# A change to a kernel

A Trainium2 kernel in raw Bass. Each change is traced through the code before it is run; then its result is given, and at the end why.

## The inputs

From the reference program:

~~~python
kernel_name = 'mk_adaln_d1_jaxref_r4_51b11c'
_drawn_inputs = setup_inputs
def setup_inputs(seed: int=0):
    np.random.seed(seed)
    _w = jnp.asarray
    def _L0_attn_setup():
        import jax, jax.numpy as jnp
        import numpy as np
        EMBED_DIM = 256
        NUM_HEADS = 16
        HEAD_DIM = EMBED_DIM // NUM_HEADS
        key = jax.random.key(seed)
        k1, k2, k3, k4 = jax.random.split(key, 4)
        B, S, D = (2, 512, EMBED_DIM)
        x = jax.random.normal(k1, (B, S, D), dtype=jnp.float32)
        xpos = jax.random.randint(k2, (B, S), 0, 512, dtype=jnp.int32)
        qkv_w = jax.random.normal(k3, (3 * D, D), dtype=jnp.float32) * D ** (-0.5)
        proj_w = jax.random.normal(k4, (D, D), dtype=jnp.float32) * D ** (-0.5)
        proj_b = jnp.zeros((D,), dtype=jnp.float32)
        return {'x': x, 'xpos': xpos, 'qkv_w': qkv_w, 'proj_w': proj_w, 'proj_b': proj_b}
    _L0_attn_in = _L0_attn_setup()
    def _L0_ffn_setup():
        import jax, jax.numpy as jnp
        import numpy as np
        B, T, D, H, R, N = (16, 256, 256, 64, 64, 8)
        key = jax.random.key(seed)
        ks = jax.random.split(key, 8)
        s = lambda k, shape, fan: jax.random.normal(k, shape, jnp.float32) / np.sqrt(fan)
        return {'x': jax.random.normal(ks[0], (B, T, D), jnp.float32), 'W_base': s(ks[1], (D, D), D), 'b_base': jnp.zeros((D,), jnp.float32), 'W_enc': s(ks[2], (N, D, H), D), 'b_enc': jnp.zeros((N, H), jnp.float32), 'W_dec': s(ks[3], (N, H, D), H), 'b_dec': jnp.zeros((N, D), jnp.float32), 'W_down': s(ks[4], (N, D, R), D), 'b_down': jnp.zeros((N, R), jnp.float32), 'W_up': s(ks[5], (N, R, D), R), 'b_up': jnp.zeros((N, D), jnp.float32), 'connected_idx': jnp.arange(N, dtype=jnp.int32)}
    _L0_ffn_in = _L0_ffn_setup()
    _L0_c = _w((lambda *s: np.random.randn(*s).astype(np.float32) * 0.05)(4, 256))
    _L0_wmod = _w((lambda *s: np.random.randn(*s).astype(np.float32) * 0.05)(256, 6 * 256) * 256 ** (-0.5))
    _d = {'L0_attn_x': _L0_attn_in['x'], 'L0_attn_xpos': _L0_attn_in['xpos'], 'L0_attn_qkv_w': _L0_attn_in['qkv_w'], 'L0_attn_proj_w': _L0_attn_in['proj_w'], 'L0_attn_proj_b': _L0_attn_in['proj_b'], 'L0_ffn_W_base': _L0_ffn_in['W_base'], 'L0_ffn_b_base': _L0_ffn_in['b_base'], 'L0_ffn_W_enc': _L0_ffn_in['W_enc'], 'L0_ffn_b_enc': _L0_ffn_in['b_enc'], 'L0_ffn_W_dec': _L0_ffn_in['W_dec'], 'L0_ffn_b_dec': _L0_ffn_in['b_dec'], 'L0_ffn_W_down': _L0_ffn_in['W_down'], 'L0_ffn_b_down': _L0_ffn_in['b_down'], 'L0_ffn_W_up': _L0_ffn_in['W_up'], 'L0_ffn_b_up': _L0_ffn_in['b_up'], 'L0_ffn_connected_idx': _L0_ffn_in['connected_idx'], 'L0_c': _L0_c, 'L0_wmod': _L0_wmod}
    _x0 = _d['L0_attn_x']
    _d['L0_attn_x'] = jax.random.normal(jax.random.fold_in(jax.random.key(seed), 1), (4, 1024, 256), dtype=_x0.dtype)
    del _x0
    return _d
def setup_inputs(seed=0):
    import zlib
    import numpy as np
    out = dict(_drawn_inputs(seed))
    spreads = {'L0_attn_proj_b': (0.0, 0.565),
     'L0_ffn_b_base': (0.0, 0.316),
     'L0_ffn_b_enc': (0.0, 0.1),
     'L0_ffn_b_dec': (0.0, 0.1),
     'L0_ffn_b_down': (0.0, 0.472),
     'L0_ffn_b_up': (0.0, 0.343)}
    factors = {'L0_attn_qkv_w': 2.818, 'L0_attn_proj_w': 2.766}
    for name, (base, spread) in spreads.items():
        noise = np.random.default_rng([zlib.crc32(name.encode()), seed]).standard_normal(out[name].shape)
        drawn = base * np.exp(spread * noise) if base else spread * noise
        out[name] = jnp.asarray(drawn.astype(out[name].dtype))
    for name, factor in factors.items():
        out[name] = (out[name] * factor).astype(out[name].dtype)
    return out
~~~

## The kernel

This version passes the check below. Parts that the changes do not touch are left out, as marked.

~~~python
from contextlib import ExitStack
import concourse.bass as bass
from concourse import mybir
F = mybir.dt.float32
R = mybir.dt.float32r
I32 = mybir.dt.int32
U32 = mybir.dt.uint32
ACT = mybir.ActivationFunctionType
ALU = mybir.AluOpType
AX = mybir.AxisListType
NB, T, D = 4, 1024, 256
NH, HD = 16, 16
NE, H = 8, 64
QC = 48
QM = QC + 2
NEB = 3
LA = 3
MD = 1
MV = 1
MJ = 2
UB = 64
EPS = 1e-5
class Queue:
    def __init__(self, sem):
        self.sem, self.n, self.ops = sem, 0, []
    def do(self, fn, *after, inc=True):
        self.n += inc
        self.ops.append((after, fn, self.sem if inc else None))
        return (self.sem, self.n)
    def emit(self, eng):
        seen = {}
        for after, fn, sem in self.ops:
            for s, n in after:
                if seen.get(id(s), 0) < n:
                    eng.wait_ge(s, n)
                    seen[id(s)] = n
            ins = fn(eng)
            if sem is not None:
                ins.then_inc(sem, 1)
class Landing:
    def __init__(self, sem):
        self.sem, self.n = sem, 0
    def ev(self):
        return (self.sem, self.n)
def adaln_block(nc, x, wqkvT, wpT, pb, wbase, bbase, wenc, benc, bencc, wdec, wdecT, bdecT,
                wdown, bdown, wup, bup, cidx, cT, wmod, consts, out):
    ctx = ExitStack()
    with ctx:
        def sb(name, shape, dt=F):
            return ctx.enter_context(nc.sbuf_tensor(name, shape, dt))
        def sem(name):
            return ctx.enter_context(nc.semaphore(name))
        pM = ctx.enter_context(nc.psum_tensor("pM", [128, 2, 512], F))
        pE = ctx.enter_context(nc.psum_tensor("pE", [128, NEB, 512], F))
        pO = ctx.enter_context(nc.psum_tensor("pO", [128, 512], F))
        pX = ctx.enter_context(nc.psum_tensor("pX", [128, 5 - NEB, 512], F))
        modd = nc.dram_tensor("modd", [NB, 6 * D], F, kind="Internal").ap()
        QO = sb("QO", [128, 2, 4, T], R)
        KO = sb("KO", [128, 2, 4, T], R)
        V = sb("V", [128, 2, 8, NH, HD + 1])
        P = sb("P", [128, 2, 4, 512])
# ... lines 62 to 65 left out
        xin = sb("xin", [128, 2, D])
# ... lines 67 to 69 left out
        X = sb("X", [128, 8, D + 2])
# ... lines 71 to 82 left out
        wug = sb("wug", [H + 1, D])
        bbr = sb("bbr", [H + 1, D])
        bc = sb("bc", [128, 4, D])
# ... lines 86 to 93 left out
        mv1 = sb("mv1", [128, 2, 2])
        rs1 = sb("rs1", [128, 2, 2])
# ... lines 96 to 102 left out
        mh = sb("mh", [128, 16], R)
        mT = sb("mT", [32, 2, 128])
        rec = sb("rec", [128, 4, 4])
        junk = sb("junk", [128, 258])
# ... lines 107 to 125 left out
        seli = sb("seli", [1, 1], I32)
        ident = cst[:, 0:128]
        bmask = cst[:, 128:130]
        iota8 = cst[0:1, 130:138]
        wmod_s = Hb[:, 0:6, :].rearrange("p a b -> p (a b)").rearrange("p (c n) -> p c n", c=2)
        wdT_s = Hb[:, 6:8, :]
        AT = Hb[:, 0:4, :].rearrange("p a b -> p (a b)").rearrange("p (c n) -> p c n", c=2)
        gt = Atok[0:NB, 0:4, :].rearrange("p (a b) n -> p a b n", a=2)
        modr = X[0:NB, :, :].rearrange("p a b -> p (a b)")
        pe, act, dve, pool = (Queue(sem(n)) for n in ("s_pe", "s_act", "s_dve", "s_pool"))
        sp = Queue(None)
        places = {}
        def dma(place, dst, src, *after, q=None):
            if place not in places:
                places[place] = Landing(sem("d_" + place))
            p = places[place]
            p.n += 16
            (q or sp).do(lambda e: e.dma_start(dst, src).then_inc(p.sem, 16), *after, inc=False)
            return p.ev()
        class Bank:
            def __init__(self, t):
                self.t, self.ev, self.held, self.at = t, None, False, 0
            def free(self, ev):
                self.ev, self.held = ev, False
        banks = [Bank(pX[:, i, :]) for i in range(5 - NEB)]
        spare = [Bank(pM[:, i, :]) for i in range(2)] + [Bank(pE[:, i, :]) for i in range(NEB)]
        turn = [0]
        use = {"banks": banks + spare}
        def grab():
            bk = min((x for x in use["banks"] if not x.held), key=lambda x: x.at)
            turn[0] += 1
            bk.held, bk.at = True, turn[0]
            return bk
        def mm(outp, lhsT, rhs, *after, start=True, stop=True, inc=True, skip=False):
            return pe.do(lambda e: e.matmul(outp, lhsT, rhs, start=start, stop=stop,
                                            skip_group_check=skip), *after, inc=inc)
        def tr(outp, in_, idn, *after, inc=True):
            return pe.do(lambda e: e.transpose(outp, in_, idn), *after, inc=inc)
        ev_cst = dma("cst", cst[:, :], consts)
        ev_cT = dma("cT", cT_s[:, :, :], cT.rearrange("(c p) b -> p c b", p=128))
        x_tiles = x.rearrange("b (t p) d -> b p t d", p=128)
        ev_xin = dma("xin", xin[:, :, :], x_tiles[0, :, 0:2, :])
        ev_wmod = dma("wmod", wmod_s, wmod.rearrange("(c p) n -> p c n", p=128))
        ev_wqkv = dma("wqkv", wqkv_s[:, :, :], wqkvT.rearrange("(c p) n -> p c n", p=128))
        def load_ffn_weights():
            evs = [
                dma("w0", wd[:, :, 0:D], wdec.rearrange("(c p) n -> p c n", p=128)),
                dma("w1", wdT_s, wdecT.rearrange("(c p) n -> p c n", p=128)),
                dma("w2", bec[:, :], bencc),
                dma("w3", bdT[:, :, :], bdecT.rearrange("(c p) n -> p c n", p=128)),
                dma("w4", wp_s[:, :, :], wpT.rearrange("(c p) n -> p c n", p=128)),
                dma("w5", wb_s[:, :, :], wbase.rearrange("(c p) n -> p c n", p=128)),
                dma("w6", wenc_s[:, :, :], wenc.rearrange("(c p) n -> p c n", p=128)),
                dma("w7", pbb[:, :], pb.to_broadcast([128, D])),
                dma("w8", nbe[:, :], benc.to_broadcast([128, 512])),
                dma("w9", bbr[H:H + 1, :], bbase),
                dma("w10", conni[:, :], cidx),
            ]
            return evs
# ... lines 185 to 213 left out
        for k, o in ((0, 512), (1, 1280)):
            a = dve.do(lambda e, k=k, o=o: e.tensor_scalar(gt[:, k, 0, :], modr[:, o:o + 256], 0.0, 2.0,
                                                           ALU.is_ge, ALU.mult), mod_ev[2])
            a = dve.do(lambda e, k=k, o=o: e.scalar_tensor_tensor(
                out=gt[:, k, 1, :], in0=modr[:, o:o + 256], scalar=-1.0, in1=modr[:, o:o + 256],
                op0=ALU.mult, op1=ALU.max))
            a = dve.do(lambda e, k=k: e.tensor_scalar(gt[:, k, 1, :], gt[:, k, 1, :], 0.25, None, ALU.max), a)
            evg.append(dve.do(lambda e, k=k, o=o: e.scalar_tensor_tensor(
                out=modr[:, o:o + 256], in0=gt[:, k, 0, :], scalar=-1.0, in1=gt[:, k, 1, :],
                op0=ALU.add, op1=ALU.mult), a))
        ev_modd = dma("modd", modd, modr[:, 0:6 * D], evc, evb, *evg)
        bk0 = grab()
        for k in range(4):
            evt = tr(bk0.t[:, NB * k:NB * k + NB], modr[:, 128 * k:128 * k + 128], ident[0:NB, 0:NB],
                     evc, ev_cst, inc=k == 3)
        ev_modT = dve.do(lambda e: e.tensor_copy(modT[:, :, :].rearrange("p a b -> p (a b)"), bk0.t[:, 0:16]), evt)
        bk0.free(ev_modT)
        last = {"P": [ev_kone] * 2, "M": None, "pO": ev_po,
                "hilo_in": None, "xin": ev_xin}
        def after(*evs):
            return [e for e in evs if e is not None]
        h1_ready = [[None] * 4 for _ in range(NB)]
        h1_read = [None]
        xin_free = [None]
        def ln1_load(b, k):
            def f():
                if (b, k) != (0, 0):
                    last["xin"] = dma("xin", xin[:, :, :], x_tiles[b, :, 2 * k:2 * k + 2, :],
                                      *after(xin_free[0]))
            return f
        def ln1_stats(b, k):
            def f():
                for t in range(2):
                    a = dve.do(lambda e, t=t: e.bn_stats(st1[:, t, :], xin[:, t, :]), last["xin"])
                for t in range(2):
                    a = dve.do(lambda e, t=t: e.bn_aggr(mv1[:, t, :], st1[:, t, :]), a)
                a = pool.do(lambda e: e.tensor_scalar(rs1[:, 0, :], mv1[:, :, 1], EPS, None, ALU.add), a, ev_pone)
                a = pool.do(lambda e: e.tensor_tensor(rs1[:, 1, :], rs1[:, 0, :], nh[:, 0:2], ALU.pow), a)
                last["rs1"] = a
            return f
        def ln1_norm(b, k):
            def f():
                for t in range(2):
                    a = dve.do(lambda e, t=t: e.tensor_scalar(xin[:, t, :], xin[:, t, :], mv1[:, t, 0:1],
                                                              rs1[:, 1, t:t + 1], ALU.subtract, ALU.mult),
                               last["rs1"])
                last["xn"] = a
            return f
        def ln1_turn(b, k):
            def f():
                bk = grab()
                for c in range(2):
                    for t in range(2):
                        a = tr(bk.t[:, 256 * c + 128 * t:256 * c + 128 * t + 128],
                               xin[:, t, 128 * c:128 * c + 128], ident, last["xn"], *after(bk.ev),
                               inc=c == 1 and t == 1)
                xin_free[0] = a
                for c in range(2):
                    g = act.do(lambda e, c=c: e.activation(
                        h1T[:, c, 256 * k:256 * k + 256], bk.t[:, 256 * c:256 * c + 256], ACT.Identity,
                        bias=modT[:, c, b:b + 1], scale=modT[:, 2 + c, b:b + 1]),
                        *after(a, ev_modT, h1_read[0]))
                bk.free(g)
                h1_ready[b][k] = g
            return f
        oct_ready = {}
        moving = []
        def move(n):
            for _ in range(n):
                while moving:
                    try:
                        next(moving[0])
                        break
                    except StopIteration:
                        moving.pop(0)
        e_done = {}
        def qk_group(b, o, w, half):
            def f():
                bk = grab()
                r0 = 256 * w + 128 * o
                for c in range(2):
                    a = mm(bk.t[:, :], wqkv_s[:, c, r0:r0 + 128], h1T[:, c, 512 * half:512 * half + 512],
                           ev_wqkv, *after(bk.ev), h1_ready[b][2 * half + 1], start=c == 0, stop=c == 1,
                           inc=c == 1)
                    if c == 0:
                        yield
                h1_read[0] = a
                cs = slice(512 * half, 512 * half + 512)
                sc = 0.25 if w == 0 else 1.0
                a = act.do(lambda e: e.activation(hi[:, cs], bk.t[:, :], ACT.Copy, scale=sc),
                           *after(a, last["hilo_in"]))
                a = dve.do(lambda e: e.scalar_tensor_tensor(out=lo[:, cs], in0=bk.t[:, :], scalar=sc,
                                                            in1=hi[:, cs].bitcast(F), op0=ALU.mult,
                                                            op1=ALU.subtract), a)
                bk.free(a)
                if half == 1:
                    slot = (2 * b + o) % 2
                    dst = KO if w else QO
                    parts = (hi, lo, hi) if w else (hi, hi, lo)
                    n = 2 * b + o
                    evs = after(a, ev_kone, e_done.get(n - 2))
                    def copies():
                        for h in range(8):
                            for r in range(3):
                                p0 = 64 * (h % 2) + 16 * r
                                ev = dma(f"op{w}{slot}", dst[p0:p0 + 16, slot, h // 2, :].bitcast(F),
                                         parts[r][16 * h:16 * h + 16, :].bitcast(F), *evs)
                                if h == 7 and r == 2:
                                    last["hilo_in"] = ev
                                    oct_ready[(n, w)] = ev
                                yield
                    moving.append(copies())
            return f
        v_ready = {}
        pv_done = {}
        def v_group(b, k):
            def f():
                bk = grab()
                for t in range(2):
                    for c in range(2):
                        tt = 2 * k + t
                        a = mm(bk.t[:, 256 * t:256 * t + 256], h1T[:, c, 128 * tt:128 * tt + 128],
                               wqkv_s[:, c, 512:768], ev_wqkv, *after(bk.ev), h1_ready[b][k],
                               start=c == 0, stop=c == 1, inc=c == 1 and t == 1)
                    if t == 0:
                        yield
                h1_read[0] = a
                a = act.do(lambda e: e.activation(V[:, b % 2, 2 * k:2 * k + 2, :, 0:HD],
                                                  bk.t[:, :].rearrange("p (t h e) -> p t h e", t=2, e=HD), ACT.Copy),
                           *after(a, pv_done.get(b - 2)))
                bk.free(a)
                v_ready[(b, k)] = a
            return f
# ... lines 347 to 349 left out
        def operand(buf, gi, j, rows, sl):
            base = 64 * (j % 2)
            return buf[base:base + rows, (gi // 2) % 2, 2 * (gi % 2) + j // 2, sl]
        def m_tile(i):
            hq, k = divmod(i, 32)
            gi, c = divmod(hq, 2)
            k, kh = divmod(k, 2)
            j, qb = divmod(k, 4)
# ... lines 358 to 360 left out
            a = mm(pM[:, s, :], operand(QO, gi, j, QC, slice(q0, q0 + 128)),
                   operand(KO, gi, j, QC, slice(512 * kh, 512 * kh + 512)), *after(last["M"][s]),
                   oct_ready[(n, 0)], oct_ready[(n, 1)])
            g = dve.do(lambda e: e.tensor_reduce(mx[:, hq % 2, k:k + 1, kh], pM[:, s, :], AX.X, ALU.max,
                                                 negate=True), *after(a, mx_free[hq % 2]))
            last["M"][s] = g
            if i % 32 == 31:
                v = mx[:, hq % 2, :, :]
                a = dve.do(lambda e: e.tensor_tensor(mxc[:, :], v[:, :, 0], v[:, :, 1], ALU.min), g)
                a = dve.do(lambda e: e.tensor_copy(mh[:, :], mxc[:, :]), a)
                dve.do(lambda e: e.tensor_copy(mhl[:, hq % 2, 0:16], mh[:, :].bitcast(F)), a)
                m_last[hq] = dve.do(lambda e: e.tensor_tensor(mhl[:, hq % 2, 16:32], mxc[:, :],
                                                              mh[:, :].bitcast(F), ALU.subtract), a)
                mx_free[hq % 2] = m_last[hq]
        def m_turn(hq):
            bk = grab()
            gi, c = divmod(hq, 2)
            a = tr(bk.t[0:32, 0:128], mhl[:, hq % 2, :], ident, m_last[hq], *after(bk.ev))
            mx_free[hq % 2] = a
            a = act.do(lambda e: e.activation(mT[:, hq % 2, :], bk.t[0:32, 0:128], ACT.Copy),
                       *after(a, m_rows.get(hq - 2)))
            bk.free(a)
            for r in range(2):
                for j in range(4):
                    p0 = 64 * (j % 2) + QC + r
                    dst = QO[p0:p0 + 1, (gi // 2) % 2, 2 * (gi % 2) + j // 2, 512 * c:512 * c + 512]
                    ev = dma(f"m{hq % 2}", dst.rearrange("p (a b) -> p a b", a=4).bitcast(F),
                             mT[16 * r + 4 * j:16 * r + 4 * j + 4, hq % 2, :], a, q=act)
            m_rows[hq] = ev
        e_count = [0]
        exp_ev = {}
        def e_tile(U, j):
            gi, u = divmod(U, 16)
            c, kb = divmod(u, 8)
            s = e_count[0] % NEB
            e_count[0] += 1
            a = mm(pE[:, s, :], operand(KO, gi, j, QM, slice(128 * kb, 128 * kb + 128)),
                   operand(QO, gi, j, QM, slice(512 * c, 512 * c + 512)),
                   *after(m_rows[2 * gi + c], last["E"][s], oct_ready[(gi // 2, 0)], oct_ready[(gi // 2, 1)]))
            e_done[gi // 2] = a
            g = act.do(lambda e: e.activation(P[:, U % 2, j, :], pE[:, s, :], ACT.Exp),
                       *after(a, last["P"][U % 2]))
            last["E"][s] = g
            exp_ev[U] = g
        def pv(U):
# ... lines 406 to 408 left out
            for j in range(4):
                h = 4 * (gi % 4) + j
                a = mm(pO[32 * j:32 * j + HD + 1, :], V[:, b % 2, kb, h, :], P[:, U % 2, j, :],
                       *after(exp_ev[U], v_ready[(b, kb // 2)], ev_vone, last["pO"] if kb == 0 else None),
                       start=kb == 0, stop=kb == 7, inc=j == 3)
            last["P"][U % 2] = a
            pv_done[b] = a
            if kb == 7:
                a = act.do(lambda e: e.activation(osb[:, :], pO[:, :], ACT.Copy), *after(a, last.get("osb")))
                last["pO"] = a
                last["osb_in"] = a
        at_ev = {}
        def o_turn(U):
            bk = grab()
            gi, u = divmod(U, 16)
            c, b, g = u // 8, gi // 4, gi % 4
            for k in range(4):
                a = tr(bk.t[:, 128 * k:128 * k + 128], osb[:, 128 * k:128 * k + 128], ident,
                       last["osb_in"], *after(bk.ev), inc=k == 3)
            last["osb"] = a
            v = bk.t[:, :].rearrange("p (k j e) -> p k j e", k=4, j=4)
# ... lines 430 to 436 left out
        st = {}
        def at_turn(b, k):
            def f():
                bk = grab()
                c, th = k // 2, k % 2
                for t in range(4):
                    a = tr(bk.t[:, 128 * t:128 * t + 128], Atok[:, 4 * th + t, 128 * c:128 * c + 128], ident,
                           last["Atok"], *after(bk.ev), inc=t == 3)
                at_ev[(b, k)] = a
                a = act.do(lambda e: e.activation(AT[:, c, 512 * th:512 * th + 512], bk.t[:, :], ACT.Copy),
                           *after(a, st.get("Hread"), st.get("setup")))
                bk.free(a)
                st["AT"] = a
            return f
        def prep(b):
            def f():
                for k, o in enumerate((512, 768, 1024, 1280)):
                    st["bc"] = dma("bc", bc[:, k, :], modd[b:b + 1, o:o + 256].to_broadcast([128, 256]),
                                   *after(ev_modd, st.get("bc_read")))
                ev = dma("x2", x2[:, :, :], x_tiles[b], *after(st.get("x2_out")))
                ga = bc[:, 0:1, :].to_broadcast([128, 2, D])
                gb = bc[:, 3:4, :].to_broadcast([128, 2, D])
                a = pool.do(lambda e: e.tensor_tensor(wpg[:, :, :], wp_s[:, :, :], ga, ALU.mult),
                            *after(st["bc"], st["w"][4], st.get("proj")))
                a = pool.do(lambda e: e.tensor_tensor(bc[:, 0, :], pbb[:, :], bc[:, 0, :], ALU.mult), a,
                            st["w"][7])
                pool.do(lambda e: e.tensor_tensor(wbg[:, :, :], wb_s[:, :, :], gb, ALU.mult), st["w"][5],
                        *after(st.get("outmm")))
                for t in range(8):
                    st["x2"] = pool.do(lambda e, t=t: e.tensor_tensor(x2[:, t, :], x2[:, t, :], bc[:, 0, :],
                                                                      ALU.add), ev, a)
            return f
        def proj(b, k):
            def f():
                bk = grab()
                for t in range(2):
                    for c in range(2):
                        tt = 2 * k + t
                        a = mm(bk.t[:, 256 * t:256 * t + 256], AT[:, c, 128 * tt:128 * tt + 128], wpg[:, c, :],
                               st["AT"], st["x2"], *after(bk.ev), start=c == 0, stop=c == 1,
                               inc=c == 1 and t == 1)
                    if t == 0:
                        yield
                st["proj"] = a
                sl = x2[:, 2 * k:2 * k + 2, :]
                a = dve.do(lambda e: e.tensor_tensor(sl, bk.t[:, :].rearrange("p (t n) -> p t n", t=2), sl,
                                                     ALU.add), a)
                bk.free(a)
                for t in range(2):
                    st["st2"] = dve.do(lambda e, t=t: e.bn_stats(st2[:, 2 * k + t, :], x2[:, 2 * k + t, :]), a)
            return f
        def ln2_stats(b):
            def f():
                a = st["st2"]
                for t in range(8):
                    a2 = dve.do(lambda e, t=t: e.bn_aggr(mv2[:, t, :], st2[:, t, :]), a)
                a = pool.do(lambda e: e.tensor_scalar(rs2[:, 0, :], mv2[:, :, 1], EPS, None, ALU.add), a2)
                st["rs2"] = pool.do(lambda e: e.tensor_tensor(rs2[:, 1, :], rs2[:, 0, :], nh[:, :], ALU.pow), a)
                if b == 0:
                    st["xone"] = pool.do(lambda e: e.memset(X[:, :, D:D + 2], 1.0), ev_modd, evt)
            return f
        def ln2_norm(b, k):
            def f():
                evs = []
                for t in (2 * k, 2 * k + 1):
                    evs.append(dve.do(lambda e, t=t: e.scalar_tensor_tensor(
                        out=X[:, t, 0:D], in0=x2[:, t, :], scalar=mv2[:, t, 0:1], in1=bc[:, 2, :],
                        op0=ALU.subtract, op1=ALU.mult), *after(st["rs2"], st["bc"], st.get("Xread"), ev_modd, evt)))
                for i, t in enumerate((2 * k, 2 * k + 1)):
                    a = dve.do(lambda e, t=t: e.scalar_tensor_tensor(
                        out=X[:, t, 0:D], in0=X[:, t, 0:D], scalar=rs2[:, 1, t:t + 1], in1=bc[:, 1, :],
                        op0=ALU.mult, op1=ALU.add), evs[i])
                st["X"] = a
                for t in (2 * k, 2 * k + 1):
                    g = act.do(lambda e, t=t: e.activation(junk2[:, :], X[:, t, 0:D], ACT.Square,
                                                           accum_out=xsq[:, t:t + 1]),
                               *after(a, st.get("xsq"), st.get("xsq_read")))
                    st["xsq"] = g
            return f
        def x_turn(b, k):
            def f():
                bk = grab()
                c, th = k % 2, k // 2
                for t in range(4):
                    a = tr(bk.t[:, 128 * t:128 * t + 128], X[:, 4 * th + t, 128 * c:128 * c + 128], ident,
                           st["X"], *after(bk.ev), inc=t == 3)
                a = act.do(lambda e: e.activation(h2T[:, c, 512 * th:512 * th + 512], bk.t[:, :], ACT.Identity,
                                                  accum_out=xbar[:, c, th:th + 1]),
                           *after(a, st.get("outmm"), st.get("Lmm")))
                bk.free(a)
                st[("h2T", th)] = a
            return f
        def enc(b, t):
            def f():
                bk = grab()
                for c in range(2):
                    a = mm(bk.t[:, :], h2T[:, c, 128 * t:128 * t + 128], wenc_s[:, c, :], st[("h2T", t // 4)],
                           st["w"][6], *after(bk.ev), start=c == 0, stop=c == 1, inc=c == 1)
                    if c == 0:
                        yield
                a = dve.do(lambda e: e.tensor_tensor(Hb[:, t, :], bk.t[:, :], nbe[:, :], ALU.max),
                           *after(a, st["nbe"], st["proj"], st.get("Hread")))
                bk.free(a)
                st["H"] = a
            return f
        def gram_c(b, p):
            def f():
                bk = grab()
                for t in range(8):
                    a = mm(bk.t[:, 0:D + 2], Hb[:, t, 128 * p:128 * p + 128], X[:, t, :], st["H"], *after(bk.ev),
                           st["xone"], start=t == 0, stop=t == 7, inc=t == 7)
                    if t in (1, 3, 5):
                        yield
                st["Xread"] = a
                a = dve.do(lambda e: e.tensor_tensor_reduce(junk[:, :], bk.t[:, 0:D + 2], wd[:, p, :], 1.0, 0.0,
                                                            ALU.mult, ALU.add, accC[:, p:p + 1]),
                           *after(a, st["wd"], st.get("junk"), st.get("acc_read")))
                bk.free(a)
                st["junk"] = a
            return f
        def gram_a(b, p):
            def f():
                bk = grab()
                for t in range(8):
                    a = mm(bk.t[:, 0:128], Hb[:, t, 128 * p:128 * p + 128], Hb[:, t, 128 * p:128 * p + 128],
                           st["H"], *after(bk.ev), start=t == 0, stop=t == 7, inc=t == 7)
                    if t == 3:
                        yield
                st["Hread"] = a
                a = dve.do(lambda e: e.tensor_tensor_reduce(junk[:, 0:128], bk.t[:, 0:128], ww[:, p, :], 1.0, 0.0,
                                                            ALU.mult, ALU.add, accA[:, p:p + 1]),
                           *after(a, st["ww"], st.get("junk"), st.get("acc_read")))
                bk.free(a)
                st["junk"] = a
            return f
        def select(b):
            def f():
                bk = grab()
                a = dve.do(lambda e: e.tensor_tensor(ps[:, :], accC[:, :], accA[:, :], ALU.add),
                           *after(st["junk"], st.get("Lmm")))
                st["acc_read"] = a
                g = dve.do(lambda e: e.tensor_reduce(xsq1[:, :], xsq[:, :], AX.X, ALU.add),
                           *after(st["xsq"], st.get("Lmm")))
                st["xsq_read"] = g
                a = dve.do(lambda e: e.tensor_tensor(
                    pl8[:, :, :], ps[:, :].unsqueeze(2).to_broadcast([128, 4, 2]),
                    bmask.unsqueeze(1).to_broadcast([128, 4, 2]), ALU.mult), a)
                L = bk.t[0:1, 0:8]
                mm(L, ones[:, 0:1], pl8[:, :, :].rearrange("p a b -> p (a b)"), a, *after(bk.ev), ev_ones,
                   stop=False, inc=False)
                for c in range(2):
                    for th in range(2):
                        mm(L, xbar[:, c, th:th + 1], bTm[:, c, :], st[("h2T", 0)], st[("h2T", 1)], st["bTm"],
                           start=False, stop=False, inc=False)
                mm(L, xsq1[:, 0:1], ones[:, :], g, start=False, stop=False, inc=False)
                a = mm(L, ones[0:1, 0:1], trow[:, :], st["trow"], start=False)
                st["Lmm"] = a
                a = dve.do(lambda e: e.tensor_scalar(sel[:, 0, :], L, -1.0 / (T * D), None, ALU.mult),
                           *after(a, st.get("seli_read")))
                bk.free(a)
                a = dve.do(lambda e: e.max(sel[:, 1, :], sel[:, 0, :]), a)
                a = dve.do(lambda e: e.max_index(selu[:, :], sel[:, 1, :], sel[:, 0, :]), a)
                a = dve.do(lambda e: e.tensor_copy(sel[:, 2, 0:1], selu[:, 0:1]), a)
                a = dve.do(lambda e: e.tensor_scalar(sel[:, 3, :], iota8, sel[:, 2, 0:1], None, ALU.is_equal), a)
                a = dve.do(lambda e: e.tensor_tensor_reduce(sel[:, 4, :], sel[:, 3, :], connf[:, :], 1.0, 0.0,
                                                            ALU.mult, ALU.add, sel[:, 5, 0:1]),
                           a, st["conn"])
                a = dve.do(lambda e: e.tensor_scalar(sel[:, 5, 1:2], sel[:, 5, 0:1], 0.0, 8.0, ALU.is_lt,
                                                     ALU.mult), a)
                a = dve.do(lambda e: e.tensor_tensor(sel[:, 5, 2:3], sel[:, 5, 0:1], sel[:, 5, 1:2], ALU.add), a)
                a = dve.do(lambda e: e.tensor_scalar(seli[:, :], sel[:, 5, 2:3], 0.0, 7.0, ALU.max, ALU.min), a)
                st["idx"] = a
            return f
        def fetch(b):
            def f():
                vals = {}
                def dyn(place, dst, src, *evs):
                    if place not in places:
                        places[place] = Landing(sem("d_" + place))
                    p = places[place]
                    p.n += 16
                    sp.do(lambda e: e.dma_start(dst, src(vals["v"])).then_inc(p.sem, 16), *evs, inc=False)
                    return p.ev()
                def load(e):
                    vals["v"] = e.value_load(seli[0:1, 0:1], min_val=0, max_val=7)
                sp.do(load, st["idx"], inc=False)
                w = after(st.get("midmm"), st.get("outmm"), st.get("relu"))
                e1 = dyn("sel", wdn[:, :, :], lambda v: wdown[bass.ds(v, 1), :, :].rearrange(
                    "a (c p) r -> p (a c) r", p=128), *w)
                e1 = dyn("sel", bdn[:, :], lambda v: bdown[bass.ds(v, 1), :].rearrange("a r -> r a"))
                e1 = dyn("sel", wug[0:H, :], lambda v: wup[bass.ds(v, 1), :, :].rearrange("a r n -> (a r) n"))
                e1 = dyn("sel", wug[H:H + 1, :], lambda v: bup[bass.ds(v, 1), :])
                st["sel"] = e1
                a = dve.do(lambda e: e.tensor_tensor(wug[H:H + 1, :], wug[H:H + 1, :], bbr[H:H + 1, :],
                                                     ALU.add), e1, st["w"][9])
                a = dve.do(lambda e: e.tensor_tensor(wug[:, :], wug[:, :], bc[0:H + 1, 3, :], ALU.mult), a)
                st["wug"] = a
                st["seli_read"] = e1
                st["bc_read"] = a
            return f
        def mid_mm(b, half):
            def f():
                bk = grab()
                for c in range(2):
                    a = mm(bk.t[0:H, :], wdn[:, c, :], h2T[:, c, 512 * half:512 * half + 512], st["sel"],
                           *after(bk.ev), start=c == 0, stop=c == 1, inc=c == 1)
                    if c == 0:
                        yield
                st["midmm"] = a
                a = act.do(lambda e: e.activation(mid[0:H, :], bk.t[0:H, :], ACT.Relu, bias=bdn[:, 0:1]),
                           *after(a, st.get("outmm")))
                bk.free(a)
                st["mid"] = a
                st["relu"] = a
            return f
        def out_mm(b, k):
            def f():
                bk = grab()
                for t in range(2):
                    tt = 2 * k + t
                    o = bk.t[:, 256 * t:256 * t + 256]
                    for c in range(2):
                        mm(o, h2T[:, c, 128 * tt:128 * tt + 128], wbg[:, c, :], *after(bk.ev), st["x2"],
                           start=c == 0, stop=False, inc=False)
                    m0 = 128 * (tt % 4)
                    a = mm(o, mid[0:H + 1, m0:m0 + 128], wug[:, :], st["mid"], st["wug"], ev_mid1,
                           start=False, inc=t == 1)
                    if t == 0:
                        yield
                st["outmm"] = a
                sl = x2[:, 2 * k:2 * k + 2, :]
                a = dve.do(lambda e: e.tensor_tensor(sl, bk.t[:, :].rearrange("p (t n) -> p t n", t=2), sl,
                                                     ALU.add), a)
                bk.free(a)
                st["x2_out"] = dma("out", out.rearrange("b (t p) d -> b p t d", p=128)[b, :, 2 * k:2 * k + 2, :],
                                   sl, a)
            return f
# ... lines 674 to 692 left out
        def setup_b():
# ... lines 694 to 698 left out
            for p in range(4):
                g = dve.do(lambda e, p=p: e.scalar_tensor_tensor(
                    out=pl8[:, p, :], in0=bk.t[:, 10 * p:10 * p + 2], scalar=2.0, in1=bmask, op0=ALU.mult,
                    op1=ALU.mult), a)
            bk.free(g)
            g = dve.do(lambda e: e.tensor_reduce(wd[:, :, D], pl8[:, :, :], AX.X, ALU.add), g)
            g = dve.do(lambda e: e.memset(wd[:, :, D + 1], 0.0))
            st["wd"] = dve.do(lambda e: e.tensor_scalar(wd[:, :, 0:D], wd[:, :, 0:D], -2.0, None, ALU.mult),
                              st["bT"])
            bk2 = grab()
            for c in range(2):
                a = mm(bk2.t[0:1, 0:8], ones[:, 0:1], bTq[:, c, :], st["bTq"], *after(bk2.ev), start=c == 0,
                       stop=c == 1, inc=c == 1)
            a = dve.do(lambda e: e.tensor_scalar(trow[:, :], bk2.t[0:1, 0:8], float(T), None, ALU.mult), a)
            bk2.free(a)
            st["trow"] = a
        def setup_c():
            bk = grab()
            for p in range(4):
                for c in range(2):
# ... lines 719 to 722 left out
            for k in range(2):
                a = dve.do(lambda e, k=k: e.tensor_scalar(
                    ww[:, :, 64 * k:64 * k + 64], bk.t[:, :].rearrange("p (a b) -> p a b", a=4)[:, :, 64 * k:64 * k + 64],
                    bmask[:, k:k + 1], None, ALU.mult), a)
            bk.free(a)
            st["ww"] = a
        plan = {}
        def at(U, *fs):
            plan.setdefault(U, []).extend(fs)
        def ln1_at(b, k, U):
            at(U, ln1_load(b, k))
            at(U + 2, ln1_stats(b, k))
            at(U + 3, ln1_norm(b, k))
            at(U + 4, ln1_turn(b, k))
        for b in range(NB + 1):
            B = UB * b
            if b < NB:
                at(B + 0, qk_group(b, 1, 0, 0))
                at(B + 1, qk_group(b, 1, 0, 1))
                at(B + 8, qk_group(b, 1, 1, 0))
                at(B + 9, qk_group(b, 1, 1, 1))
            if b >= 1:
                q = b - 1
                at(B + 2, at_turn(q, 0), at_turn(q, 1), at_turn(q, 2), at_turn(q, 3))
                for k, u in enumerate((3, 5, 6, 7)):
                    at(B + u, proj(q, k))
                at(B + 10, ln2_stats(q))
                for k in range(4):
                    at(B + 11 + k, ln2_norm(q, k))
                for k in range(4):
                    at(B + 13 + k, x_turn(q, k))
                for t, u in enumerate((17, 18, 19, 21, 22, 23, 25, 26)):
                    at(B + u, enc(q, t))
                for p, (u, v) in enumerate(((27, 30), (31, 35), (36, 39), (40, 45))):
                    at(B + u, gram_c(q, p))
                    at(B + v, gram_a(q, p))
                at(B + 47, select(q))
                at(B + 48, fetch(q))
                for h in range(2):
                    at(B + 53 + 4 * h, mid_mm(q, h))
                    at(B + 54 + 4 * h, out_mm(q, 2 * h))
                    at(B + 55 + 4 * h, out_mm(q, 2 * h + 1))
            if b < NB:
                at(B + 60, prep(b))
            if b == 0:
                at(2, setup_a)
                at(4, setup_b)
                at(6, setup_c)
            if b + 1 < NB:
                for k in range(4):
                    ln1_at(b + 1, k, B + 12 + 4 * k)
                at(B + 33, qk_group(b + 1, 0, 0, 0))
                at(B + 34, qk_group(b + 1, 0, 0, 1))
                at(B + 42, qk_group(b + 1, 0, 1, 0))
                at(B + 43, qk_group(b + 1, 0, 1, 1))
                for k, u in enumerate((49, 50, 51, 56)):
                    at(B + u, v_group(b + 1, k))
        for k in range(4):
            for f in (ln1_load, ln1_stats, ln1_norm, ln1_turn):
                f(0, k)()
        for w in range(2):
            for half in range(2):
                for _ in qk_group(0, 0, w, half)():
                    pass
            move(99)
        for k in range(4):
            for _ in v_group(0, k)():
                pass
        st["w"] = load_ffn_weights()
        n_m = 32 * 8 * NB
        m_next = 0
        def m_some(n):
            nonlocal m_next
            for _ in range(n):
                if m_next < n_m:
                    m_tile(m_next)
                    m_next += 1
        last["M"] = [bk.ev for bk in spare[0:2]]
        use["banks"] = banks + spare[2:]
        m_some(32)
        m_turn(0)
        m_some(4 * LA)
        NU = UB * NB
        last["E"] = [bk.ev for bk in spare[2:]]
        use["banks"] = banks
        going = []
        def step(n=1):
            for _ in range(n):
                while going:
                    try:
                        next(going[0])
                        break
                    except StopIteration:
                        going.pop(0)
        def pieces(fs):
            for f in fs:
                g = f()
                if g is not None:
                    yield from g
                    yield
        for U in range(NU):
# ... lines 824 to 841 left out
        for bk, ev in zip(spare, last["M"] + last["E"]):
# ... lines 843 to 845 left out
        for U in sorted(k for k in plan if k >= NU):
# ... lines 847 to 852 left out
        def _(e):
            sp.emit(e)
        @block.tensor
        def _(e):
            pe.emit(e)
        @block.vector
        def _(e):
            dve.emit(e)
        @block.scalar
        def _(e):
            act.emit(e)
        @block.gpsimd
        def _(e):
            pool.emit(e)
def kernel(**inputs):
# ... lines 868 to 891 left out
    args = [nc.dram_tensor(n, a.shape, mybir.dt.from_np(a.dtype), kind="ExternalInput").ap()
            for n, a in arrays.items()]
    out = nc.dram_tensor("out_0", (NB, T, D), F, kind="ExternalOutput").ap()
# ... lines 895 to 898 left out
~~~

## The check

Each version is built for the chip and then run in the instruction-level simulator with its race detector on. The run must end, and the outputs must be finite and agree with the reference within bounds. A version can fail by a data race, a semaphore race, a deadlock, NaN or inf, wrong values, a read of memory that it has not written, or a refusal by the build. The simulator fills memory that was never written with NaN and refuses most reads of bytes that still belong to an earlier tile. The race detector takes semaphore waits and drains, with what follows from them, as order. Queue order serves between TensorE's matmuls and transposes, except in the row-tile case below; on another engine it does not order a compute instruction's write after an earlier compute instruction's read, whatever the distance. It also counts as data races, when nothing orders them, two engines on one PSUM bank and 32-partition quadrant, reads included; two matmuls from different row tiles of one tiling mode into one bank and quadrant; and two Pool instructions in which different Q7 cores both read or both write the same 16 partitions, the cores being counted from each operand's start partition. A wait on an engine's compute instruction covers its earlier compute instructions. Most reads of SBUF or PSUM bytes last written under another tensor's name are refused, padding included.

## Change 1, to the kernel above

~~~diff
--- before.py
+++ after.py
@@ -14,7 +14,7 @@
 QC = 48
 QM = QC + 2
 NEB = 3
-LA = 3
+LA = 4
 MD = 1
 MV = 1
 MJ = 2
@@ -135,12 +135,12 @@
         pe, act, dve, pool = (Queue(sem(n)) for n in ("s_pe", "s_act", "s_dve", "s_pool"))
         sp = Queue(None)
         places = {}
-        def dma(place, dst, src, *after, q=None):
+        def dma(place, dst, src, *after):
             if place not in places:
                 places[place] = Landing(sem("d_" + place))
             p = places[place]
             p.n += 16
-            (q or sp).do(lambda e: e.dma_start(dst, src).then_inc(p.sem, 16), *after, inc=False)
+            sp.do(lambda e: e.dma_start(dst, src).then_inc(p.sem, 16), *after, inc=False)
             return p.ev()
         class Bank:
             def __init__(self, t):
@@ -245,6 +245,8 @@
             def f():
                 for t in range(2):
                     a = dve.do(lambda e, t=t: e.bn_stats(st1[:, t, :], xin[:, t, :]), last["xin"])
+                    if t == 0:
+                        yield
                 for t in range(2):
                     a = dve.do(lambda e, t=t: e.bn_aggr(mv1[:, t, :], st1[:, t, :]), a)
                 a = pool.do(lambda e: e.tensor_scalar(rs1[:, 0, :], mv1[:, :, 1], EPS, None, ALU.add), a, ev_pone)
@@ -254,10 +256,9 @@
         def ln1_norm(b, k):
             def f():
                 for t in range(2):
-                    a = dve.do(lambda e, t=t: e.tensor_scalar(xin[:, t, :], xin[:, t, :], mv1[:, t, 0:1],
-                                                              rs1[:, 1, t:t + 1], ALU.subtract, ALU.mult),
-                               last["rs1"])
-                last["xn"] = a
+                    last["xn"] = pool.do(lambda e, t=t: e.tensor_scalar(
+                        xin[:, t, :], xin[:, t, :], mv1[:, t, 0:1], rs1[:, 1, t:t + 1], ALU.subtract,
+                        ALU.mult), last["rs1"])
             return f
         def ln1_turn(b, k):
             def f():
@@ -385,7 +386,7 @@
                     p0 = 64 * (j % 2) + QC + r
                     dst = QO[p0:p0 + 1, (gi // 2) % 2, 2 * (gi % 2) + j // 2, 512 * c:512 * c + 512]
                     ev = dma(f"m{hq % 2}", dst.rearrange("p (a b) -> p a b", a=4).bitcast(F),
-                             mT[16 * r + 4 * j:16 * r + 4 * j + 4, hq % 2, :], a, q=act)
+                             mT[16 * r + 4 * j:16 * r + 4 * j + 4, hq % 2, :], a)
             m_rows[hq] = ev
         e_count = [0]
         exp_ev = {}
@@ -483,6 +484,7 @@
                                                      ALU.add), a)
                 bk.free(a)
                 for t in range(2):
+                    yield
                     st["st2"] = dve.do(lambda e, t=t: e.bn_stats(st2[:, 2 * k + t, :], x2[:, 2 * k + t, :]), a)
             return f
         def ln2_stats(b):
@@ -499,15 +501,19 @@
             def f():
                 evs = []
                 for t in (2 * k, 2 * k + 1):
+                    if t % 2:
+                        yield
                     evs.append(dve.do(lambda e, t=t: e.scalar_tensor_tensor(
                         out=X[:, t, 0:D], in0=x2[:, t, :], scalar=mv2[:, t, 0:1], in1=bc[:, 2, :],
                         op0=ALU.subtract, op1=ALU.mult), *after(st["rs2"], st["bc"], st.get("Xread"), ev_modd, evt)))
                 for i, t in enumerate((2 * k, 2 * k + 1)):
+                    yield
                     a = dve.do(lambda e, t=t: e.scalar_tensor_tensor(
                         out=X[:, t, 0:D], in0=X[:, t, 0:D], scalar=rs2[:, 1, t:t + 1], in1=bc[:, 1, :],
                         op0=ALU.mult, op1=ALU.add), evs[i])
-                st["X"] = a
+                st[("X", k)] = a
                 for t in (2 * k, 2 * k + 1):
+                    yield
                     g = act.do(lambda e, t=t: e.activation(junk2[:, :], X[:, t, 0:D], ACT.Square,
                                                            accum_out=xsq[:, t:t + 1]),
                                *after(a, st.get("xsq"), st.get("xsq_read")))
@@ -519,7 +525,7 @@
                 c, th = k % 2, k // 2
                 for t in range(4):
                     a = tr(bk.t[:, 128 * t:128 * t + 128], X[:, 4 * th + t, 128 * c:128 * c + 128], ident,
-                           st["X"], *after(bk.ev), inc=t == 3)
+                           st[("X", 2 * th + t // 2)], *after(bk.ev), inc=t == 3)
                 a = act.do(lambda e: e.activation(h2T[:, c, 512 * th:512 * th + 512], bk.t[:, :], ACT.Identity,
                                                   accum_out=xbar[:, c, th:th + 1]),
                            *after(a, st.get("outmm"), st.get("Lmm")))
@@ -571,7 +577,6 @@
             return f
         def select(b):
             def f():
-                bk = grab()
                 a = dve.do(lambda e: e.tensor_tensor(ps[:, :], accC[:, :], accA[:, :], ALU.add),
                            *after(st["junk"], st.get("Lmm")))
                 st["acc_read"] = a
@@ -581,6 +586,10 @@
                 a = dve.do(lambda e: e.tensor_tensor(
                     pl8[:, :, :], ps[:, :].unsqueeze(2).to_broadcast([128, 4, 2]),
                     bmask.unsqueeze(1).to_broadcast([128, 4, 2]), ALU.mult), a)
+                yield
+                yield
+                yield
+                bk = grab()
                 L = bk.t[0:1, 0:8]
                 mm(L, ones[:, 0:1], pl8[:, :, :].rearrange("p a b -> p (a b)"), a, *after(bk.ev), ev_ones,
                    stop=False, inc=False)
@@ -733,7 +742,7 @@
             at(U, ln1_load(b, k))
             at(U + 2, ln1_stats(b, k))
             at(U + 3, ln1_norm(b, k))
-            at(U + 4, ln1_turn(b, k))
+            at(U + 5, ln1_turn(b, k))
         for b in range(NB + 1):
             B = UB * b
             if b < NB:
@@ -748,10 +757,10 @@
                     at(B + u, proj(q, k))
                 at(B + 10, ln2_stats(q))
                 for k in range(4):
-                    at(B + 11 + k, ln2_norm(q, k))
-                for k in range(4):
-                    at(B + 13 + k, x_turn(q, k))
-                for t, u in enumerate((17, 18, 19, 21, 22, 23, 25, 26)):
+                    at(B + 11 + k + k // 2, ln2_norm(q, k))
+                for k, u in enumerate((14, 14, 18, 18)):
+                    at(B + u, x_turn(q, k))
+                for t, u in enumerate((17, 18, 19, 20, 21, 22, 23, 25)):
                     at(B + u, enc(q, t))
                 for p, (u, v) in enumerate(((27, 30), (31, 35), (36, 39), (40, 45))):
                     at(B + u, gram_c(q, p))
@@ -770,7 +779,7 @@
                 at(6, setup_c)
             if b + 1 < NB:
                 for k in range(4):
-                    ln1_at(b + 1, k, B + 12 + 4 * k)
+                    ln1_at(b + 1, k, B + 11 + 4 * k)
                 at(B + 33, qk_group(b + 1, 0, 0, 0))
                 at(B + 34, qk_group(b + 1, 0, 0, 1))
                 at(B + 42, qk_group(b + 1, 0, 1, 0))
@@ -779,7 +788,8 @@
                     at(B + u, v_group(b + 1, k))
         for k in range(4):
             for f in (ln1_load, ln1_stats, ln1_norm, ln1_turn):
-                f(0, k)()
+                for _ in f(0, k)() or ():
+                    pass
         for w in range(2):
             for half in range(2):
                 for _ in qk_group(0, 0, w, half)():
~~~

### Trace

1. The diff in order, no judgement yet.
- `LA = 3` becomes 4: how far M tiles run ahead (`pM`, `mx`).
- `dma` loses `q`; everything goes to the SP queue.
- `ln1_stats` yields after its first `bn_stats` (`st1`, `xin`).
- `ln1_norm` moves from Vector to Pool: `xin` in place, reading `mv1` and `rs1`; `last["xn"]` becomes an `s_pool` event.
- `m_turn`: the eight row DMAs move from the ScalarE queue to SP.
- `proj`, `ln2_norm`: yields added; `st["X"]` becomes `st[("X", k)]`.
- `x_turn` waits on `st[("X", 2 * th + t // 2)]`.
- `select`: `grab()` is delayed past three yields.
- Plan: `ln1_turn` goes from U+4 to U+5; `ln2_norm` to 11, 12, 14, 15; `x_turn` to 14, 14, 18, 18; `enc` slots shift; `ln1_at` base goes from B+12 to B+11.
- The prologue iterates generators with `or ()`.

2. `LA = 4`. `m_some(4 * LA)` issues 16 extra M tiles before the loop instead of 12. `m_tile` is partly left out, and the loop that uses LA is left out. What prints: `last["M"][s]` guards the `pM` slot, `mx_free[hq % 2]` guards `mx`. 32+16 = 48 tiles reach into hq 1 only, whose `mx` half is the other one. No fault on the printed lines.

3. `dma` and `m_turn`. Could SP head-of-line blocking deadlock? Every `after` event is a tuple returned by an earlier `do`, `dma` or `dyn`, so each queue waits only on work created earlier in build order. That order is a topological order for all queues, so no cycle arises. The row DMA waits on `a`, the ScalarE copy into `mT`, explicitly, so the data is complete before SP reads `mT`. The copy that later overwrites `mT` waits on `m_rows.get(hq - 2)`, the full count of `d_m{hq % 2}`. Did the row writes into QO depend on the ScalarE queue for ordering after something else? The octet copies that fill rows 0 to 47 touch different partitions from row 48 and 49, and the E matmul that last read those rows two octets back precedes, on PE, the transpose whose ScalarE copy is waited on. Closed.

4. `ln1_norm` on Pool. Operands: `xin`, `mv1`, `rs1` are all SBUF, so no PSUM reaches Pool. Inputs: `mv1` comes from Vector `bn_aggr`; Pool's first `rs1` op waits on that event `a`, and the norm follows it on the same queue. `rs1[:, 1, :]` comes from Pool; the norm waits on `last["rs1"]`, an `s_pool` count. `bn_stats` reads of `xin` precede `bn_aggr`, which Pool waited for, so the in-place write follows them. The two norms take t = 0 and t = 1, disjoint columns. The operation itself is ordered on its inputs. What overwrites `xin` next remains, and belongs to the plan.

5. The plan of `ln1_at`, by hand, for b = 0. `ln1_at(1, k, 11 + 4 * k)`:
- k = 0: load 11, stats 13, norm 14, turn 16.
- k = 1: load 15, stats 17, norm 18, turn 20.
- k = 2: load 19, stats 21, norm 22, turn 24.
- k = 3: load 23, stats 25, norm 26, turn 28.
Before the change, k = 0 had turn at 16 and k = 1 had load at 16, with the turn appended to `plan[16]` first. Now load (1,1) is at 15 and turn (1,0) is at 16.

6. Does anything still keep load (1,1) off `xin`? The load is `dma("xin", xin[:, :, :], x_tiles[b, :, 2 * k:2 * k + 2, :], *after(xin_free[0]))`. `xin_free[0]` is assigned only in `ln1_turn`: `xin_free[0] = a`. At plan entry 15 the latest completed turn is that of (0,3) in the prologue, so the DMA waits for a PE count reached long before. `xin` is `[128, 2, D]`: the axis of 2 is t, and a load fills all of it. There is no second buffer.

7. What the overlap touches. Norm (1,0) at entry 14 writes `xin` on Pool; transposes of (1,0) at entry 16 read it on PE, waiting for `last["xn"]` and `bk.ev`. The DMA created at entry 15 writes the same bytes and waits for neither. Could another SP wait order it? SP waits refer only to events made before the DMA, and the transposes are made after it, so none can put these reads before the DMA. Does the transpose wait on the DMA instead? It names `last["xn"]`, not `last["xin"]`; `bk.ev` is a bank release. Nor could that repair the data, since tile (1,1) raw would then be transposed in place of tile (1,0).

8. Could the left-out driver loop undo this? The plan is keyed by U, and the printed `pieces` and `step` take `going[0]` until it stops, so earlier entries finish first. For load (1,1) to follow turn (1,0), entry 16 would have to be issued before entry 15. The loop is not printed, but the keys stand as printed. Middle trip k = 1: load (1,2) at 19 against turn (1,1) at 20, with `xin_free` from turn (1,0). Last pair: load (1,3) at 23 against turn (1,2) at 24. Batches 2 and 3 repeat it. The prologue calls load, stats, norm, turn in turn for each k and is sound.

9. Correction to the scope of step 4: the next stats' writes of `rs1` and `mv1` used to follow the norm through the xin DMA, the PE turn and `last["xn"]`. With load (1,1) detached from turn (1,0), that chain is lost too, so Pool's overwrite of `rs1` after its own earlier read has no chain of waits through the load. Turn (1,0) at 16 precedes stats (1,1) at 17 in issue, but the stats wait only on `last["xin"]`. A second exposure of the same cause.

10. Remaining places. `x_turn` at 14: entry 14 lists norm 2 first, norms 0 and 1 ran at 11 and 12, and th = 0 needs `("X", 0)` and `("X", 1)`. At 18, th = 1 needs 2 and 3, from 14 and 15. `enc` t = 0..3 at 17 to 20 needs `("h2T", 0)` from 14; t = 4 at 21 needs `("h2T", 1)` from 18. `select` grabs its bank after the yields and frees it without another yield. `fetch` at 48 follows by FIFO, so `st["idx"]` is fresh. `for _ in f(0, k)() or ()` handles functions that return None.

11. Weighing. The `xin` overwrite is certain in structure: the DMA of tile k+1 has no ordering with the transposes of tile k, nor with Pool's norm of it. The values may well also be wrong, but that follows from the same accesses, and the race detector sees unordered write against read first. Forecast: a data race on `xin` between the SP load and the Pool norm or the PE transposes, in batch 1.

Verdict before the run: it fails with a data race (chance of passing: 4 in 100).

### Result

The version failed with a data race.

~~~text
RaceCondition: Single-core race (core 0)
WRITE(xin) without proper synchronization with prior op WRITE(xin) that updates d_xin to 80, but this WRITE only waited on d_xin >= 64. Both are SDMA packets (numbered per (queue, engine) ring, over the whole run, in the order their producers registered them): prior is packets on HWDGE queue of SP (qSPDynamicHW) engines 0,1,2,3,4,5,6,7,8,9,10,11,12,13,14,15 (#118 on engine 0); current is packets on HWDGE queue of SP (qSPDynamicHW) engines 0,1,2,3,4,5,6,7,8,9,10,11,12,13,14,15 (#143 on engine 0): same ring (engine 0), but no packet from #118 up to (not including) #143 carries DMB or WB, and a b [cut]
Prior Instruction I-186 :  SP DMACopy wait:S[s_pe]>=8 out=[dt.float32@xin_set:[[512, 128], [256, 2], [1, 256]]] in=[dt.float32@in_x_set+262144:[[256, 128], [32768, 2], [1, 256]]] queue=qSPDynamicHW mode=Copy oob_is_err=True cce_op=AluOpType.bypass single_packet=False ant_dge_precooked=True  update:S[d_xin]+=16
Current Instruction I-212 :  SP DMACopy out=[dt.float32@xin_set:[[512, 128], [256, 2], [1, 256]]] in=[dt.float32@in_x_set+327680:[[256, 128], [32768, 2], [1, 256]]] queue=qSPDynamicHW mode=Copy oob_is_err=True cce_op=AluOpType.bypass single_packet=False ant_dge_precooked=True  update:S[d_xin]+=16
~~~

## Trying a fix

Steps 5 to 7 found it: I-186 is load (1,0), raising `d_xin` to 80; I-212 is load (1,1), its old `xin_free[0]` wait already spent, knowing only 64. The message is cut after "b". Loads must follow the previous turn; spacing five keeps the U+5 turn.

~~~diff
--- before.py
+++ after.py
@@ -780,5 +780,5 @@
             if b + 1 < NB:
                 for k in range(4):
-                    ln1_at(b + 1, k, B + 11 + 4 * k)
+                    ln1_at(b + 1, k, B + 11 + 5 * k)
                 at(B + 33, qk_group(b + 1, 0, 0, 0))
                 at(B + 34, qk_group(b + 1, 0, 0, 1))
~~~

Turns now fall at 16, 21, 26, 31 and next loads at 16, 21, 26; each turn is appended to its entry first, so `xin_free[0]` names it. The load then follows transposes and Pool norm, which also restores the chain for `mv1` and `rs1`. Turn 31 still precedes `qk_group` at 33. The remaining risk is a fault hidden behind the first one, or the left-out loop's pacing; neither looks likely. Chance of passing: 86 in 100.

The patched version passed the check.

The run confirms that five entries between loads cure the fault. By the printed lines the added order is the one that the single `xin` buffer needs; the patched version was not run on a chip. The turn at U + 5 and the norm on Pool stay. Given up is the spacing of four: the last load moves from 23 to 26 and its turn from 28 to 31. The prologue, which runs each tile's turn before the next load, needs no mending. That the left-out loop issues the entries in the order of their keys was assumed, and that its pacing does no harm was a guess; the pass bears both out for this version only.

## Why change 1 failed

The rule that decides is on the Trainium skill's DMA page: a shared queue or engine does not order a later write after an earlier one; a wait on something that follows the first DMA's completion does. Before the change, turn and next load shared an entry (12 + 4 = 16), the turn listed first, so the load waited on transposes that follow the earlier load. A chip could be harmed too, since tile (1,1) could land before tile (1,0) is read; this was not run.

The trace in hindsight. Steps 5 and 6 decided it: they place the load before the turn that should free its buffer.

Step 11 is false in "sees unordered write against read first": the report is write against write, load against load, a pair that step 7 did not list.

Step 9's second exposure is not established. It weighs only `last["xin"]`, but a Vector `m_tile` reduce waiting on a PE matmul queued after turn (1,0) would order the `mv1` overwrite, and with it Pool's `rs1` overwrite, which waits on `bn_aggr`; whether one falls there is in the left-out loop. The patched version has the chain through the load again.

Step 2, and step 3's claim about the E matmul's place, rest on left-out lines.

To carry over. When a staged schedule over a single buffer gains a stage, compare the spacing of successive loads with the distance to the step that sets their free event. If the next load is created first, it captures the older event, and its wait does not cover the buffer's latest load or the reads of it.
